# A change to a kernel

A Trainium2 kernel in raw Bass. Each change is traced through the code before it is run; then its result is given, and at the end why.

## The inputs

From the reference program:

~~~python
kernel_name = 'mk_decoder_preln_d1_seqx_r4_1a9427'
~~~

The reference program's inputs, by name, type and shape:

~~~text
x: float32 [8, 112, 256]
ctx_1024: float32 [8, 375, 256]
mask_Bx1xSxS2_ik1: int32 [8, 1, 112, 375]
L0_attn_Wq: float32 [256, 256]
L0_attn_bq: float32 [256]
L0_attn_Wk: float32 [256, 256]
L0_attn_bk: float32 [256]
L0_attn_Wv: float32 [256, 256]
L0_attn_bv: float32 [256]
L0_attn_Wo: float32 [256, 256]
L0_attn_bo: float32 [256]
L0_xattn_Wq: float32 [16, 16]
L0_xattn_Wk: float32 [16, 16]
L0_xattn_Wv: float32 [16, 16]
L0_xattn_Wo: float32 [256, 256]
L0_xattn_bo: float32 [256]
L0_ffn_norm_w: float32 [256]
L0_ffn_Wg: float32 [8, 256]
L0_ffn_Wq: float32 [256, 256]
L0_ffn_Wk: float32 [8, 256, 256]
L0_ffn_Wv: float32 [8, 256, 256]
L0_ffn_Wf: float32 [8, 256, 256]
L0_ffn_gnorm_w: float32 [256]
L0_ffn_Wo: float32 [256, 256]
~~~

## The kernel

This version passes the check below. Parts that the changes do not touch are left out, as marked.

~~~python
import concourse.bass as bass
from concourse import mybir
from contextlib import ExitStack
NB, S, D, NK = 8, 112, 256, 375
KC, NC3 = 125, 3
NE, NT = 8, 21
NSLOT = NT * 128
WC = 2 * 768
C_ID, C_LE, C_LC, C_GT, C_LT, C_BD, C_BD2, C_HM, C_PR, C_SL, C_TH, C_CB = (
    0, 128, 256, 384, 512, 640, 768, 896, 904, 968, 989, 996)
C_CE = C_CB + 112
C_CL = C_CE + 8
C_SB = C_CL + 1
C_N = C_SB + NT
CAP = NB * S
class Queue:
    def __init__(self, sem):
        self.sem, self.n, self.items = sem, 0, []
    def put(self, fn, *waits, sig=True):
        self.items.append((fn, [w for w in waits if w is not None], sig))
        if sig:
            self.n += 1
            return (self.sem, self.n)
        return None
    def dma(self, fn, sem, *waits):
        sem[1] += 16
        self.items.append((fn, [w for w in waits if w is not None], sem[0]))
        return (sem[0], sem[1])
    def play(self, eng):
        seen = {}
        for fn, waits, sig in self.items:
            for s, v in waits:
                if seen.get(id(s), 0) < v:
                    eng.wait_ge(s, v)
# ... lines 35 to 40 left out
def decoder_kernel(nc, x, ctx, ctxT, mask, wself, wos_d, bself, wxq, wxk, wxv, wxo, rows, wg, wmoe, wq_moe, wo_moe,
                   consts, out):
    f32, bf16, i32 = mybir.dt.float32, mybir.dt.bfloat16, mybir.dt.int32
    ALU, ACT, AX = mybir.AluOpType, mybir.ActivationFunctionType, mybir.AxisListType
    X = AX.X
    root = ExitStack()
    with root:
        def sbuf(stack, name, shape, dt=f32):
            return stack.enter_context(nc.sbuf_tensor(name, shape, dt))
        def semaphore(name):
            return root.enter_context(nc.semaphore(name))
        PE, DVE, ACTE, POOL, SP = (Queue(semaphore(n)) for n in ("q_pe", "q_dve", "q_act", "q_pool", "q_sp"))
        dsem = lambda name: [semaphore(name), 0]
        T = {}
        def W(*key):
            return T.get(key)
        ps = root.enter_context(nc.psum_tensor("ps", [128, 8, 512], f32))
        bank_free = {7: None}
        cst = sbuf(root, "cst", [128, C_N])
        xbo = sbuf(root, "xbo", [S, NB, D])
        y = sbuf(root, "y", [S, NB, D])
        wm = sbuf(root, "wm", [128, NE * WC])
        wqm = sbuf(root, "wqm", [128, 2, 256])
        wom = sbuf(root, "wom", [128, 2, 256])
        rw_sb = sbuf(root, "rw_sb", [S, 5, 256])
        pb = sbuf(root, "pb", [S, NB, NE])
        pc = sbuf(root, "pc", [S, NB, NE])
        mb = sbuf(root, "mb", [S, NB, NE])
        mk = sbuf(root, "mk", [S, 2, NB, NE])
        jk = sbuf(root, "jk", [S, 2, NB, NE])
        rs = sbuf(root, "rs", [S, NB, 4])
        tv = sbuf(root, "tv", [S, 2, NB])
        cum = sbuf(root, "cum", [128, NB + 1, NE])
        idf = sbuf(root, "idf", [S, 2, NB])
        idu = sbuf(root, "idu", [S, 2, NB], i32)
        idg = sbuf(root, "idg", [128, NT], i32)
        e8 = sbuf(root, "e8", [128, 6, NE])
        th = sbuf(root, "th", [128, NE, 7])
        stt = sbuf(root, "stt", [128, NB, NE])
        etf = sbuf(root, "etf", [128, 2, NT, NE])
        etr = sbuf(root, "etr", [128, 2, NT])
        st = sbuf(root, "st", [S, NB, 3, 12])
        epow = sbuf(root, "epow", [S, 1])
        zer = sbuf(root, "zer", [128, 256])
        rwt_ = sbuf(root, "rwt", [S, 2, NB])
        idx_ = sbuf(root, "idx", [S, 2, NB], i32)
        segc_ = sbuf(root, "segc", [128, NT])
        eti_ = sbuf(root, "eti", [1, NT], i32)
        one_ = sbuf(root, "one_", [S, 128])
        one8 = sbuf(root, "one8", [128, NE])
        ident = cst[:, C_ID:C_ID + 128]
        x2 = xbo
        xs_d = nc.dram_tensor("xs_d", [NE * CAP, 256], f32)
        o_d = nc.dram_tensor("o_d", [NSLOT, 256], f32)
        att = ExitStack()
        ws = sbuf(att, "ws", [128, 3, 2, 256])
# ... lines 97 to 119 left out
        PR = 4
# ... lines 121 to 127 left out
        yT = sbuf(att, "yT", [128, 2, 2, S])
        sq = sbuf(att, "sq", [S, D])
        x1 = sbuf(att, "x1", [S, 2, D])
        def load(name, dst, src, q=SP, *waits):
            T[name] = q.dma(lambda e: e.dma_start(dst, src), dsem("l_" + name), *waits)
        xr = x.rearrange("b s d -> s b d")
        load("x0", xbo[:, 0:2, :], xr[:, 0:2, :])
# ... lines 135 to 143 left out
        def load_mask(b):
            T["mki", b] = SP.dma(lambda e: e.dma_start(mki[:, b % 2, :], mask[b, 0, :, :]), d_mk[b % 2], W("mkb", b - 2))
        def load_ctx(b):
            T["cx", b] = SP.dma(lambda e: e.dma_start(cx[:, b % 3, :, 0:D], cxr[b]), d_cx[b % 3], W("pv", "c", b - 3))
            T["cxT", b] = SP.dma(lambda e: e.dma_start(cxT[:, b % 3, :, :], ctxT[b].rearrange("(t p) k -> p t k", p=128)),
                                 d_ct[b % 3], W("st", "c", b - 3))
# ... lines 150 to 153 left out
        load("wxv", bdv[:, :], wxv)
        load("wxo", wxo_s[:, :, :], wxo.rearrange("g p n -> p g n"))
        load("wos", wos[:, :, :], wos_d.rearrange("g p n -> p g n"))
        load("wg", wg_s[:, :, :], wg.rearrange("(t p) n -> p t n", p=128))
        load("x", xbo[:, 2:NB, :], xr[:, 2:NB, :])
        load_mask(1)
        load_ctx(1)
        load_ctx(2)
        T["zer"] = POOL.put(lambda e: e.memset(zer[:, :], 0.0))
        zsem = dsem("zsem")
        def clear(i, *waits):
            T["zero"] = SP.dma(lambda e: e.dma_start(
                xs_d[1024 * i:1024 * i + 1024, :].rearrange("(a p) d -> p a d", p=128),
                zer[:, :].unsqueeze(1).to_broadcast([128, 8, 256])), zsem, T["zer"], *waits)
        later = [lambda *w, i=i: clear(i, *w) for i in range(CAP // 128)]
        later += [lambda *w: load("wqm", wqm[:, :, :], wq_moe.rearrange("(t p) n -> p t n", p=128), SP, *w),
                  lambda *w: load("wom", wom[:, :, :], wo_moe.rearrange("(t p) n -> p t n", p=128), SP, *w)]
        later += [lambda *w, i=i: load(f"wm{i}", wm[:, i * WC:(i + 1) * WC].rearrange("p (t n) -> p t n", t=2),
                                       wmoe[i].rearrange("(t p) n -> p t n", p=128), SP, *w) for i in range(NE)]
        ACTE.put(lambda e: e.preload_act_table_set("natural_log_exp_and_others"), sig=False)
        T["epow"] = POOL.put(lambda e: e.memset(epow[:, :], -0.5))
        T["one8"] = POOL.put(lambda e: e.memset(one8[:, :], 1.0))
        T["e5"] = POOL.put(lambda e: e.memset(e8[:, 5, 0:1], 0.0))
        T["ones"] = POOL.put(lambda e: e.memset(one_[:, :], 1.0))
        T["vpad"] = POOL.put(lambda e: e.memset(va[:, :, D:D + 16], 0.0))
        T["cpad"] = POOL.put(lambda e: e.memset(cx[:, :, :, D:D + 16], 0.0))
        def mm(o, l, r, start, stop, *waits, sig=False):
            return PE.put(lambda e: e.matmul(o, l, r, start=start, stop=stop), *waits, sig=sig)
        def tr(o, i, n, *waits, sig=False):
            return PE.put(lambda e: e.transpose(o, i, ident[0:n, 0:n]), *waits, sig=sig)
        def ln_stats(src, b, j, *waits):
            v = st[:, b, j, :]
            a = DVE.put(lambda e: e.bn_stats(v[:, 0:6], src), *waits)
            a = DVE.put(lambda e: e.bn_aggr(v[:, 6:8], v[:, 0:6]), a)
            a = POOL.put(lambda e: e.tensor_scalar(v[:, 8:9], v[:, 7:8], 1e-5, None, ALU.add), a, T["epow"])
            return POOL.put(lambda e: e.tensor_tensor(v[:, 9:10], v[:, 8:9], epow[:, :], ALU.pow), a)
        def ln_apply(dst, src, b, j, *waits):
            v = st[:, b, j, :]
            return DVE.put(lambda e: e.tensor_scalar(dst, src, v[:, 6:7], v[:, 9:10], ALU.subtract, ALU.mult), *waits)
        def xn_stats(kind, b):
            src = xbo[:, b, :] if kind == "s" else x1[:, b % 2, :]
            T["xn_stats", kind, b] = ln_stats(src, b, 0 if kind == "s" else 1, (T["x0"] if b < 2 else T["x"]) if kind == "s" else T["x1", b])
        def make_xn(kind, b):
# ... lines 197 to 203 left out
            else:
                T["x1b", b] = POOL.put(lambda e: e.tensor_tensor(x2[:, b, :], x1[:, b % 2, :], rw_sb[:, 2, :], ALU.add),
                                       T["x1", b], T["xn", "c", b])
        def transpose2(key, src, dst, b, *waits, free=None):
            for t in range(2):
                a = tr(ps[:, 7, S * t:S * t + S], src[:, 128 * t:128 * t + 128], S, bank_free[7], T["ident"], *waits,
                       sig=t == 1)
            T[key + "_tr", b] = a
            r = ACTE.put(lambda e: e.activation(dst.rearrange("p t n -> p (t n)"), ps[:, 7, 0:2 * S], ACT.Copy), a,
                         free)
            bank_free[7] = r
            return r
        def make_xnT(kind, b):
            j = 0 if kind == "s" else 1
            T["xnT", kind, b] = transpose2("xnT" + kind, xn[:, j, :], xnT[:, j, :, :], b,
                                           T["xn", kind, b], free=W("xnT_used", kind, b - 1))
# ... lines 220 to 239 left out
        def make_qz(kind, b):
            k = (0 if kind == "s" else 2) + b % 2
            hm = hms if kind == "s" else hmq
            for t in range(2):
                src = qk[:, b % 2, t, :] if kind == "s" else qx[:, t, :]
                q = DVE if b < 2 and t == 0 else POOL
                T["qz", kind, b, t] = q.put(lambda e, src=src, t=t: e.tensor_tensor(
                    qz[:, k, t, :, :], src.unsqueeze(1).to_broadcast([128, 8, S]), hm[:, :, :], ALU.mult),
                    T["qk" if kind == "s" else "qx", b], T["hms"], W("st", kind, b - 2))
        def cross_q(b):
            for t in range(2):
                a = mm(ps[:, 7, S * t:S * t + S], bdq[:, :], xnT[:, 1, t, :], True, True, bank_free[7],
                       T["xnT", "c", b], T["bdq"], sig=t == 1)
            T["xnT_used", "c", b] = a
            r = ACTE.put(lambda e: e.activation(qx[:, :, :].rearrange("p t n -> p (t n)"), ps[:, 7, 0:2 * S], ACT.Copy),
                         a, W("qz", "c", b - 1, 0), W("qz", "c", b - 1, 1))
            T["qx", b] = bank_free[7] = r
        def mask_bias(b):
            T["mkb", b] = DVE.put(lambda e: e.tensor_scalar(mkb[:, b, :], mki[:, b % 2, :], 0.0, 1e20,
                                                            ALU.is_equal, ALU.mult), T["mki", b])
            if b + 2 < NB:
                load_mask(b + 2)
        def inverse_sums(kind, b):
            k = 0 if kind == "s" else 1
            a = DVE.put(lambda e: e.reciprocal(sm[:, k, :], mx[:, b, k, 1, :]), T["P", kind, b])
            T["smx", kind, b] = DVE.put(lambda e: e.tensor_copy(
                smx[:, k, :, :], sm[:, k, :].unsqueeze(2).to_broadcast([S, 16, 32])), a, W("rT_p", kind, b - 1))
# ... lines 267 to 274 left out
        def normed(kind, b):
            k = 0 if kind == "s" else 1
            r = DVE.put(lambda e: e.tensor_tensor(
                onT[:, k, :, :].rearrange("p t n -> p (t n)"), ps[:, 5 + k, 0:4 * S],
                rT[:, k, :, :].rearrange("p t n -> p (t n)"), ALU.mult), T["rT", kind, b], T["pv", kind, b],
                W("op", kind, b - 1))
            T["onT", kind, b] = bank_free[5 + k] = r
        def out_proj(kind, b):
            k = 0 if kind == "s" else 1
            for g in range(4):
                w = wos[:, g, :] if kind == "s" else fo[:, g, :]
                a = mm(ps[0:S, 7, 0:256], onT[:, k, g, :], w, g == 0, g == 3, bank_free[7], T["onT", kind, b],
                       T["fo"], T["wos"], sig=g == 3)
            T["op", kind, b] = a
            if kind == "s":
                r = DVE.put(lambda e: e.tensor_tensor(x1[:, b % 2, :], ps[0:S, 7, 0:256], xbo[:, b, :], ALU.add), a,
                            T["xbo", b], W("x1b", b - 2))
                T["x1", b] = bank_free[7] = r
            else:
                T["x2", b] = bank_free[7] = DVE.put(lambda e: e.tensor_tensor(
                    x2[:, b, :], ps[0:S, 7, 0:256], x2[:, b, :], ALU.add), a, T["x1b", b])
        def ffn_stats(b):
            T["ffn_stats", b] = ln_stats(x2[:, b, :], b, 2, T["x2", b])
        def ffn_norm1(b):
            T["xh", b] = ln_apply(y[:, b, :], x2[:, b, :], b, 2, T["ffn_stats", b])
            v = st[:, b, 2, :]
            a = ACTE.put(lambda e: e.activation(sq[:, :], y[:, b, :], ACT.Square, accum_out=v[:, 10:11]), T["xh", b],
                         W("sq", b - 1))
            T["sq", b] = a
            a = POOL.put(lambda e: e.tensor_scalar(v[:, 8:9], v[:, 10:11], 1.0 / D, 1e-5, ALU.mult, ALU.add), a)
            T["rr", b] = POOL.put(lambda e: e.tensor_tensor(v[:, 11:12], v[:, 8:9], epow[:, :], ALU.pow), a)
        def ffn_norm2(b):
            v = st[:, b, 2, :]
            T["y", b] = DVE.put(lambda e: e.scalar_tensor_tensor(y[:, b, :], y[:, b, :], v[:, 11:12], rw_sb[:, 3, :],
                                                                 ALU.mult, ALU.mult), T["rr", b], T["xh", b])
        def ffn_yT(b):
            T["yT", b] = transpose2("yT", y[:, b, :], yT[:, b % 2, :, :], b, T["y", b], free=W("yT_used", b - 2))
        def ffn_logits(b):
            for t in range(2):
                a = mm(ps[0:S, 7, 0:NE], yT[:, b % 2, t, :], wg_s[:, t, :], t == 0, t == 1, bank_free[7], T["yT", b],
                       T["wg"], sig=t == 1)
            T["yT_used", b] = a
            c = DVE.put(lambda e: e.tensor_reduce(rs[:, b, 0:1], ps[0:S, 7, 0:NE], axis=X, op=ALU.max, negate=True), a)
            T["pb", b] = bank_free[7] = ACTE.put(lambda e: e.activation(
                pb[:, b, :], ps[0:S, 7, 0:NE], ACT.Exp, bias=rs[:, b, 0:1], accum_out=rs[:, b, 1:2]), c)
            chains["r"] += route(b)
        def seq(fn, *waits):
            return DVE.put(fn, (DVE.sem, DVE.n), *waits)
        xsem = dsem("xsem")
        prio = cst[0:S, C_PR:C_PR + NE]
        def route(b):
            p, q = pb[:, b, :], pc[:, b, :]
            rv = lambda k: rs[:, b, k:k + 1]
            def step(fn, *waits):
                T["route", b] = DVE.put(fn, W("route", b), *waits)
                return T["route", b]
            def best(k):
                return [lambda: step(lambda e: e.tensor_reduce(tv[:, k, b:b + 1], p, axis=X, op=ALU.max)),
                        lambda: step(lambda e: e.scalar_tensor_tensor(q, p, tv[:, k, b:b + 1], prio, ALU.is_equal,
                                                                     ALU.mult)),
                        lambda: step(lambda e: e.tensor_reduce(rv(3), q, axis=X, op=ALU.max)),
                        lambda: step(lambda e: e.tensor_scalar(mk[:, k, b, :], q, rv(3), None, ALU.is_equal))]
            def both():
                T["mb", b] = step(lambda e: e.tensor_tensor(mb[:, b, :], mk[:, 0, b, :], mk[:, 1, b, :], ALU.add))
            def count():
                mm(ps[0:S, 7, 0:NE], cst[0:S, C_LT:C_LT + S], mb[:, b, :], True, True, T["mb", b], bank_free[7])
                a = mm(ps[:, 7, NE:2 * NE], one_[:, :], mb[:, b, :], True, True, T["ones"], sig=True)
                T["q", b] = step(lambda e: e.tensor_tensor(q, ps[0:S, 7, 0:NE], cum[0:S, b, :], ALU.add), a)
                T["cum", b + 1] = bank_free[7] = DVE.put(lambda e: e.tensor_tensor(
                    cum[:, b + 1, :], cum[:, b, :], ps[:, 7, NE:2 * NE], ALU.add))
            def slot(k):
                T["slot", b] = DVE.put(lambda e: e.tensor_tensor_reduce(
                    jk[:, k, b, :], q, mk[:, k, b, :], 1.0, 0.0, ALU.mult, ALU.add, idf[:, k, b:b + 1]), T["q", b])
            def scatter():
                T["idx", b] = DVE.put(lambda e: e.tensor_copy(idu[:, :, b], idf[:, :, b]), T["slot", b])
                for k in range(2):
                    T["xs_all"] = POOL.dma(lambda e, k=k: e.indirect_dma_start(
                        out=xs_d.ap(), out_offset=bass.IndirectOffsetOnAxis(ap=idu[:, k, b:b + 1], axis=0),
                        in_=y[:, b, :], in_offset=None), xsem, T["idx", b], T["y", b], T["zero"])
            wait = lambda: None
            return [wait, lambda: step(lambda e: e.reciprocal(rv(2), rv(1)), T["pb", b]),
                    lambda: step(lambda e: e.tensor_scalar(p, p, rv(2), None, ALU.mult)), *best(0),
                    lambda: step(lambda e: e.scalar_tensor_tensor(p, mk[:, 0, b, :], -4.0, p, ALU.mult, ALU.add)),
                    *best(1), both, wait, wait, count, wait, lambda: slot(0), lambda: slot(1), scatter]
        units = []
        EB, PB = 3, 2
# ... lines 361 to 425 left out
        def prologue(b):
            return [lambda: xn_stats("s", b), lambda: make_xn("s", b), lambda: make_xnT("s", b), lambda: self_qk(b),
                    lambda: (make_qz("s", b), self_v(b))]
        def middle(b):
            return [lambda: (out_proj("s", b), xn_stats("c", b)), lambda: make_xn("c", b),
                    lambda: make_xnT("c", b), lambda: cross_q(b), lambda: make_qz("c", b)]
        def epilogue(b):
            return [lambda: (out_proj("c", b), ffn_stats(b)), lambda: ffn_norm1(b), lambda: ffn_norm2(b),
                    lambda: ffn_yT(b), lambda: ffn_logits(b)]
        def combine():
            T["bdq_p"] = mm(ps[:, 7, 0:128], wxq_s[:, :], wxk_s[:, :], True, True, T["wxq"], T["wxk"], bank_free[7],
                            sig=True)
            T["bdq"] = DVE.put(lambda e: e.scalar_tensor_tensor(bdq[:, :], ps[:, 7, 0:128], -0.0625, cst[:, C_BD:C_BD + 128],
                                                                ALU.mult, ALU.mult), T["bdq_p"])
            for k in range(2):
                for g in (2 * k, 2 * k + 1):
                    a = mm(ps[:, 6 + k, 256 * (g % 2):256 * (g % 2) + 256], bdv[:, :], wxo_s[:, g, :], True, True,
                           T["wxv"], T["wxo"], T["bdq"], sig=True)
                T["fo"] = bank_free[6 + k] = DVE.put(lambda e, k=k: e.tensor_copy(
                    fo[:, 2 * k:2 * k + 2, :].rearrange("p t n -> p (t n)"), ps[:, 6 + k, :]), a)
# ... lines 446 to 452 left out
            T["cum", 0] = DVE.put(lambda e: e.tensor_copy(cum[:, 0, :], cst[:, C_CE:C_CE + NE]), T["cst"])
# ... lines 454 to 468 left out
        TL, VL, SL, NL = 2, 3, 3, 4
        def side_step(n):
            ready = [k for k in "pme" if chains[k] and n - ran[k] >= (2 if n > 11 else 1)]
            if ready:
                k = min(ready, key=lambda k: ran[k])
                chains[k].pop(0)()
                ran[k] = n
        def route_step():
            if chains["r"]:
                chains["r"].pop(0)()
        def need(k, *key):
            while key not in T:
                chains[k].pop(0)()
        def ended(n, f=None):
            if 0 <= n < len(units):
                kind, b, g = units[n]
                if g == (3 if kind == "s" else 15):
                    if f:
                        f(kind, b)
                    return kind, b
            return None
        for n in range(len(units) + NL + 1):
# ... lines 491 to 513 left out
            ended(n - SL, spread_sums)
            route_step()
            side_step(n)
            if n % 3 == 2 and later:
                later.pop(0)(T["E", n])
        for k in "pme":
            while chains[k]:
                chains[k].pop(0)()
                for i in range(4):
                    route_step()
        done_att = (ACTE.sem, ACTE.n), (PE.sem, PE.n), (POOL.sem, POOL.n), (DVE.sem, DVE.n)
        att.close()
        G = lambda name, shape, dt=f32: sbuf(root, name, shape, dt)
        RX, RV = 3, 4
        xs = G("xs", [128, RX, 256])
        xsT = G("xsT", [128, RX, 256])
        kq = G("kq", [128, 2, 512])
        sg = G("sg", [128, 2, 512])
        vv = G("vv", [128, RV, 256])
        u = G("u", [128, 2, 768])
        fm = G("fm", [128, 2, 256])
        ss = G("ss", [128, 2, 256])
        mc = G("mc", [128, RV, 128])
        tcm = G("tcm", [128, 2, 128])
        trm = G("trm", [128, 2, 128])
        pl = G("pl", [128, NT + 1])
        fl = G("fl", [128, 2, NT + 1])
        dc = G("dc", [128, 2, 512])
        ed = G("ed", [128, 2, 256])
# ... lines 543 to 565 left out
        idx, rwt, segc, eti = idx_, rwt_, segc_, eti_
        seg3 = sbuf(root, "seg3", [128, NT, 64])
        seq(lambda e: e.tensor_tensor(e8[:, 0, :], cum[:, NB, :], cum[:, 0, :], ALU.subtract))
        seq(lambda e: e.tensor_tensor(th[:, :, :], e8[:, 0, :].unsqueeze(2).to_broadcast([128, NE, 7]),
                                      cst[:, C_TH:C_TH + 7].unsqueeze(1).to_broadcast([128, NE, 7]), ALU.is_gt))
        seq(lambda e: e.tensor_reduce(e8[:, 1, :], th[:, :, :], axis=X, op=ALU.add))
        seq(lambda e: e.tensor_tensor_scan(e8[:, 3, :], one8[:, :], e8[:, 1, :], 0.0, ALU.mult, ALU.add), T["one8"])
        seq(lambda e: e.tensor_tensor(e8[:, 3, :], e8[:, 3, :], e8[:, 1, :], ALU.subtract))
        seq(lambda e: e.tensor_scalar(e8[:, 3, :], e8[:, 3, :], 128.0, None, ALU.mult))
        T["dl"] = seq(lambda e: e.tensor_tensor(e8[:, 4, :], e8[:, 3, :], cum[:, 0, :], ALU.subtract))
        seq(lambda e: e.tensor_tensor(e8[:, 5, 1:NE], e8[:, 4, 0:NE - 1], e8[:, 4, 1:NE], ALU.subtract), T["e5"])
        seq(lambda e: e.tensor_tensor(etf[:, 0, :, :], cst[:, C_SB:C_SB + NT].unsqueeze(2).to_broadcast([128, NT, NE]),
                                      e8[:, 3, :].unsqueeze(1).to_broadcast([128, NT, NE]), ALU.is_ge))
        seq(lambda e: e.tensor_tensor(etf[:, 1, :, :], etf[:, 0, :, :],
                                      e8[:, 5, :].unsqueeze(1).to_broadcast([128, NT, NE]), ALU.mult))
        seq(lambda e: e.tensor_reduce(etr[:, :, :], etf[:, :, :, :], axis=X, op=ALU.add))
        seq(lambda e: e.tensor_tensor(etr[:, 1, :], etr[:, 1, :], cst[:, C_SL:C_SL + NT], ALU.add))
        T["idg"] = seq(lambda e: e.tensor_scalar(idg[:, :], etr[:, 1, :], cst[:, C_CL:C_CL + 1], None, ALU.min))
        T["eti"] = DVE.put(lambda e: e.tensor_scalar(eti[:, :], etr[0:1, 0, :], float(WC), -float(WC), ALU.mult, ALU.add))
        seq(lambda e: e.tensor_tensor(stt[:, :, :], cum[:, 0:NB, :], e8[:, 4, :].unsqueeze(1).to_broadcast([128, NB, NE]),
                                      ALU.add))
        seq(lambda e: e.tensor_tensor(
            seg3[:, :, :], cst[:, C_SL:C_SL + NT].unsqueeze(2).to_broadcast([128, NT, 64]),
            stt[:, :, :].rearrange("p b n -> p (b n)").unsqueeze(1).to_broadcast([128, NT, 64]), ALU.is_ge), *done_att)
        T["segc"] = seq(lambda e: e.tensor_reduce(segc[:, :], seg3[:, :, :], axis=X, op=ALU.add))
        def token_slots():
            seq(lambda e: e.tensor_tensor(jk[:, :, :, :].rearrange("p k b n -> p (k b) n"),
# ... lines 593 to 596 left out
            T["idx"] = seq(lambda e: e.tensor_tensor(idx[:, :, :], idf[:, :, :], rwt[:, :, :], ALU.add))
# ... lines 598 to 604 left out
        v2 = lambda a: a.rearrange("p (h n) -> p h n", h=2)
        d_xs = [dsem(f"d_xs{i}") for i in range(RX)]
        def bankw(k):
            return bank_free.get(k)
        def g_load(t):
            T["xs", t] = POOL.dma(lambda e: e.indirect_dma_start(
                out=xs[:, t % RX, :], out_offset=None, in_=xs_d.ap(),
                in_offset=bass.IndirectOffsetOnAxis(ap=idg[:, t:t + 1], axis=0)), d_xs[t % RX],
                T["xs_all"], W("xsT_p", t - RX), T["z1"], T["idg"])
        def g_x(t):
            for i in range(2):
                a = tr(ps[:, 4, 128 * i:128 * i + 128], xs[:, t % RX, 128 * i:128 * i + 128], 128, T["xs", t],
                       bankw(4), sig=i == 1)
            T["xsT_p", t] = a
            T["xsT", t] = bank_free[4] = ACTE.put(lambda e: e.activation(xsT[:, t % 2, :], ps[:, 4, 0:256], ACT.Copy),
                                                  a, W("proj", t - 2), T["z1"])
            if t + RX < NT:
                g_load(t + RX)
        def g_proj(t):
            def dyn(o, i, lo, n, start, stop):
                def f(e):
                    off = e.snap(regs[t], min_val=0, max_val=(NE - 1) * WC)
                    return e.matmul(o, xsT[:, t % 2, 128 * i:128 * i + 128],
                                    wm[:, bass.ds(off + (i * 768 + lo), n)], start=start, stop=stop)
                return f
            for i in range(2):
                PE.put(dyn(ps[:, t % 2, 0:256], i, 0, 256, i == 0, i == 1), bankw(t % 2), T["xsT", t],
                       *(T[f"wm{n}"] for n in range(NE)), sig=False)
            for i in range(2):
                a = mm(ps[:, t % 2, 256:512], xsT[:, t % 2, 128 * i:128 * i + 128], wqm[:, i, :], i == 0, i == 1,
                       T["wqm"], sig=i == 1)
            T["pkq", t] = a
            for i in range(2):
                a = PE.put(dyn(ps[:, 2, 0:512], i, 256, 512, i == 0, i == 1), bankw(2), sig=i == 1)
            T["proj", t] = a
        def g_softplus(t):
            r = t % 2
            ACTE.put(lambda e: e.activation(u[:, r, 0:512], ps[:, r, :], ACT.Abs), T["pkq", t], W("g8", t - 2),
                     T["z1"], T["g_all"])
            a = ACTE.put(lambda e: e.activation(u[:, r, 512:768], ps[:, 2, 256:512], ACT.Abs), T["proj", t])
            T["vv", t] = ACTE.put(lambda e: e.activation(vv[:, t % RV, :], ps[:, 2, 0:256], ACT.Copy),
                                  W("ov", t - RV), W("h_p", t - RV))
            a = ACTE.put(lambda e: e.activation(u[:, r, :], u[:, r, :], ACT.Exp, scale=-1.0), a)
            T["u", t] = ACTE.put(lambda e: e.activation(u[:, r, :], u[:, r, :], ACT.Ln, bias=1.0), a)
        def g_logsig(t):
            r = t % 2
            T["ls", t] = DVE.put(lambda e: e.scalar_tensor_tensor(sg[:, r, :], ps[:, r, :], 0.0, u[:, r, 0:512],
                                                                  ALU.min, ALU.subtract), T["u", t], W("kq", t - 2),
                                 T["z1"])
            T["g8", t] = bank_free[2] = DVE.put(lambda e: e.scalar_tensor_tensor(
                fm[:, r, :], ps[:, 2, 256:512], 0.0, u[:, r, 512:768], ALU.min, ALU.subtract), T["vv", t],
                W("G", t - 2), W("ss0", t - 2))
        def g_sig(t):
            r = t % 2
            T["sg", t] = ACTE.put(lambda e: e.activation(sg[:, r, :], sg[:, r, :], ACT.Exp), T["ls", t])
            c = T["ss0", t] = ACTE.put(lambda e: e.activation(ss[:, r, :], fm[:, r, :], ACT.Exp, scale=0.125),
                                       T["g8", t], W("si", t - 2), W("srem", t - 2))
            T["ss", t] = POOL.put(lambda e: e.tensor_scalar(ss[:, r, :], ss[:, r, :], -1.0, 1.0, ALU.mult, ALU.add), c)
        def g_kq(t):
            r = t % 2
            T["kq", t] = bank_free[r] = DVE.put(lambda e: e.tensor_tensor(kq[:, r, :], ps[:, r, :], sg[:, r, :],
                                                                         ALU.mult), T["sg", t],
                                                W("kqT_p", t - 2), W("h_p", t - 2))
        def g_mask(t):
            r = t % 2
            a = tr(ps[:, 7, 0:128], segc[:, t:t + 1].to_broadcast([128, 128]), 128, T["segc"], bankw(7), sig=True)
            row, col = ps[:, 7, 0:128], segc[:, t:t + 1]
            DVE.put(lambda e: e.scalar_tensor_tensor(mc[:, t % RV, :], row, col, le, ALU.is_equal, ALU.mult), a,
                    W("G", t - RV), W("am", t - RV), W("tm", t - RV), T["z1"])
            DVE.put(lambda e: e.scalar_tensor_tensor(tcm[:, r, :], row, col, lc, ALU.is_equal, ALU.mult), W("G", t - 2))
            T["msk", t] = DVE.put(lambda e: e.scalar_tensor_tensor(trm[:, r, :], row, col, gt, ALU.is_equal, ALU.mult))
            c = T["pl", t] = bank_free[7] = DVE.put(lambda e: e.tensor_copy(pl[:, t + 1:t + 2], ps[:, 7, 127:128]),
                                                    T["z5"])
            DVE.put(lambda e: e.tensor_tensor(fl[:, 0, t:t + 1], col, pl[:, t:t + 1], ALU.is_equal), T["pl", t - 1], c)
            T["fl", t] = DVE.put(lambda e: e.tensor_tensor(fl[:, 1, t:t + 1], col, pl[:, t + 1:t + 2], ALU.is_equal))
        def g_kqT(t):
            r = t % 2
            for i in range(4):
                a = tr(ps[:, 3, 128 * i:128 * i + 128], kq[:, r, 128 * i:128 * i + 128], 128, T["kq", t], bankw(3),
                       sig=i == 3)
            T["kqT_p", t] = a
            c = ACTE.put(lambda e: e.activation(qT[:, r, :, :].rearrange("p a n -> p (a n)"), ps[:, 3, 256:512],
                                                ACT.Copy), a, W("p2", t - 2), W("at", t - 2))
            for hb in range(2):
                c = ACTE.put(lambda e, hb=hb: e.activation(
                    ktz[64 * hb:64 * hb + 64, r, hb:4:2, :], v2(ps[64 * hb:64 * hb + 64, 3, 0:256]), ACT.Copy))
            T["kqT", t] = bank_free[3] = c
        def g_decay(t):
            r = t % 2
            mm(ps[:, 4, 0:256], tcm[:, r, :], fm[:, r, :], True, True, T["msk", t], T["g8", t], bankw(4))
            a = mm(ps[:, 4, 256:512], mc[:, t % RV, :], fm[:, r, :], True, True, sig=True)
            b = mm(ps[:, 5, 0:256], trm[:, r, :], fm[:, r, :], True, True, bankw(5), sig=True)
# ... lines 697 to 809 left out
            T["od", t] = SP.dma(lambda e: e.dma_start(o_d[128 * t:128 * t + 128, :], oo[:, r, :]), osem[r], c)
# ... lines 811 to 830 left out
        def f_gather(b):
            for k in range(2):
                T["ga", b] = POOL.dma(lambda e, k=k: e.indirect_dma_start(
                    out=fin[:, b % 4, k, :], out_offset=None, in_=o_d.ap(),
                    in_offset=bass.IndirectOffsetOnAxis(ap=idx[:, k, b:b + 1], axis=0)), gsem[b % 4],
                    T["od", NT - 1], T["od", NT - 2], T["idx"], W("fs", b - 4))
# ... lines 837 to 854 left out
        def f_out(b):
            k0 = 2 + b % 2
            for i in range(2):
                a = mm(ps[0:S, k0, 0:256], fT[:, b % 2, i, :], wom[:, i, :], i == 0, i == 1, T["fT", b], T["wom"],
                       bankw(k0), sig=i == 1)
            T["fo2", b] = a
            c = bank_free[k0] = DVE.put(lambda e: e.tensor_tensor(x2[:, b, :], x2[:, b, :], ps[0:S, k0, 0:256],
                                                                  ALU.add), a)
            T["done"] = SP.dma(lambda e: e.dma_start(out[b], x2[:, b, :]), d_out, c)
        for n in range(NB + 3):
            for f, b in ((f_gather, n), (f_sum, n - 1), (f_norm, n - 2), (f_out, n - 3)):
                if 0 <= b < NB:
                    f(b)
        SP.put(lambda e: e.nop(), T["done"], T["zero"], T["xs_all"], T["od", NT - 1], T["od", NT - 2], sig=False)
        blk = root.enter_context(nc.Block())
        @blk.sync
        def _(e):
            SP.play(e)
        @blk.tensor
        def _(e):
            regs.extend(e.alloc_register(f"expert{t}") for t in range(NT))
            PE.play(e)
        @blk.vector
        def _(e):
            DVE.play(e)
        @blk.scalar
        def _(e):
            ACTE.play(e)
        @blk.gpsimd
        def _(e):
            POOL.play(e)
def constants():
# ... lines 887 to 895 left out
    c[:, C_BD2:C_BD2 + 128] = j // 64 == i // 64
    c[:, C_HM:C_HM + 8] = j // 16 == np.arange(8)[None, :]
    c[:, C_PR:C_PR + 64] = 8 - np.arange(64)[None, :] % 8
    c[:, C_SL:C_SL + 21] = 128 * np.arange(21)[None, :] + j
    c[:, C_TH:C_TH + 7] = 128 * np.arange(7)[None, :]
    c[:, C_CB:C_CB + 112] = np.where(i[:, 0:112] > j, -1e30, 0.0)
    c[:, C_CE:C_CE + 8] = CAP * np.arange(8)[None, :]
    c[:, C_SB:C_SB + 21] = 128 * np.arange(21)[None, :]
    c[:, C_CL] = NE * CAP - 128 + np.arange(128)
    return c
def kernel(**inputs):
    import numpy as np
    import concourse.bacc as bacc
    from concourse.bass_utils import run_bass_kernel_spmd
    g = {k: np.asarray(v) for k, v in inputs.items()}
    c = np.ascontiguousarray
    ffn = np.concatenate([g["L0_ffn_Wk"].transpose(0, 2, 1), g["L0_ffn_Wv"].transpose(0, 2, 1),
                          g["L0_ffn_Wf"].transpose(0, 2, 1)], axis=2)
    def head_rows(w):
        r = np.zeros((4, 4, 32, 256), w.dtype)
        r[:, :, 0:16, :] = w.reshape(4, 4, 16, 256)
        return r.reshape(4, 128, 256)
    wxv = np.zeros((128, 128), g["L0_xattn_Wv"].dtype)
    for j in range(0, 128, 32):
        wxv[j:j + 16, j:j + 16] = g["L0_xattn_Wv"]
    arrays = {
        "x": g["x"], "ctx": g["ctx_1024"], "ctxT": g["ctx_1024"].transpose(0, 2, 1), "mask": g["mask_Bx1xSxS2_ik1"],
        "wself": np.stack([g["L0_attn_Wq"], g["L0_attn_Wk"], g["L0_attn_Wv"]]),
        "wos": head_rows(g["L0_attn_Wo"]),
        "bself": np.stack([g["L0_attn_bq"][0:128], g["L0_attn_bq"][128:], g["L0_attn_bk"][0:128],
                           g["L0_attn_bk"][128:]], axis=1),
        "wxq": np.tile(g["L0_xattn_Wq"], (1, 8)), "wxk": np.tile(g["L0_xattn_Wk"], (1, 8)),
        "wxv": wxv, "wxo": head_rows(g["L0_xattn_Wo"].T),
        "rows": np.concatenate([g["L0_attn_bv"], g["L0_attn_bo"], g["L0_xattn_bo"], g["L0_ffn_norm_w"],
                                g["L0_ffn_gnorm_w"]]),
        "wg": g["L0_ffn_Wg"].T, "wmoe": ffn, "wq_moe": g["L0_ffn_Wq"].T, "wo_moe": g["L0_ffn_Wo"].T,
        "consts": constants(),
    }
    arrays = {"in_" + k: c(v) for k, v in arrays.items()}
    nc = bacc.Bacc("TRN2", target_bir_lowering=False, num_devices=1)
    args = [nc.dram_tensor(k, a.shape, mybir.dt.from_np(a.dtype), kind="ExternalInput").ap() for k, a in arrays.items()]
    args.append(nc.dram_tensor("out0", (NB, S, D), mybir.dt.float32, kind="ExternalOutput").ap())
    decoder_kernel(nc, *args)
    r = run_bass_kernel_spmd(nc, [arrays], core_ids=[0])
    return r.results[0]["out0"]
~~~

## The check

Each version is built for the chip and then run in the instruction-level simulator with its race detector on. The run must end, and the outputs must be finite and agree with the reference within bounds. A version can fail by a data race, a semaphore race, a deadlock, NaN or inf, wrong values, a read of memory that it has not written, or a refusal by the build. The simulator fills memory that was never written with NaN and refuses most reads of bytes that still belong to an earlier tile.

## Change 1, to the kernel above

~~~diff
--- before.py
+++ after.py
@@ -9,8 +9,7 @@
 C_ID, C_LE, C_LC, C_GT, C_LT, C_BD, C_BD2, C_HM, C_PR, C_SL, C_TH, C_CB = (
     0, 128, 256, 384, 512, 640, 768, 896, 904, 968, 989, 996)
 C_CE = C_CB + 112
-C_CL = C_CE + 8
-C_SB = C_CL + 1
+C_SB = C_CE + 8
 C_N = C_SB + NT
 CAP = NB * S
 class Queue:
@@ -58,7 +57,7 @@
         bank_free = {7: None}
         cst = sbuf(root, "cst", [128, C_N])
         xbo = sbuf(root, "xbo", [S, NB, D])
-        y = sbuf(root, "y", [S, NB, D])
+        y = sbuf(root, "y", [S, 3, 2 * D])
         wm = sbuf(root, "wm", [128, NE * WC])
         wqm = sbuf(root, "wqm", [128, 2, 256])
         wom = sbuf(root, "wom", [128, 2, 256])
@@ -74,14 +73,14 @@
         idf = sbuf(root, "idf", [S, 2, NB])
         idu = sbuf(root, "idu", [S, 2, NB], i32)
         idg = sbuf(root, "idg", [128, NT], i32)
-        e8 = sbuf(root, "e8", [128, 6, NE])
+        e8 = sbuf(root, "e8", [128, 7, NE])
         th = sbuf(root, "th", [128, NE, 7])
         stt = sbuf(root, "stt", [128, NB, NE])
-        etf = sbuf(root, "etf", [128, 2, NT, NE])
-        etr = sbuf(root, "etr", [128, 2, NT])
+        etf = sbuf(root, "etf", [128, 3, NT, NE])
+        etr = sbuf(root, "etr", [128, 3, NT])
         st = sbuf(root, "st", [S, NB, 3, 12])
         epow = sbuf(root, "epow", [S, 1])
-        zer = sbuf(root, "zer", [128, 256])
+        zer = sbuf(root, "zer", [128, 2 * D])
         rwt_ = sbuf(root, "rwt", [S, 2, NB])
         idx_ = sbuf(root, "idx", [S, 2, NB], i32)
         segc_ = sbuf(root, "segc", [128, NT])
@@ -90,7 +89,7 @@
         one8 = sbuf(root, "one8", [128, NE])
         ident = cst[:, C_ID:C_ID + 128]
         x2 = xbo
-        xs_d = nc.dram_tensor("xs_d", [NE * CAP, 256], f32)
+        xs_d = nc.dram_tensor("xs_d", [NE * CAP + 1, 2 * D], f32)
         o_d = nc.dram_tensor("o_d", [NSLOT, 256], f32)
         att = ExitStack()
         ws = sbuf(att, "ws", [128, 3, 2, 256])
@@ -161,13 +160,14 @@
         load_ctx(2)
         T["zer"] = POOL.put(lambda e: e.memset(zer[:, :], 0.0))
         zsem = dsem("zsem")
+        T["zero"] = SP.dma(lambda e: e.dma_start(xs_d[NE * CAP:NE * CAP + 1, :], zer[0:1, :]), zsem, T["zer"])
         def clear(i, *waits):
             T["zero"] = SP.dma(lambda e: e.dma_start(
-                xs_d[1024 * i:1024 * i + 1024, :].rearrange("(a p) d -> p a d", p=128),
-                zer[:, :].unsqueeze(1).to_broadcast([128, 8, 256])), zsem, T["zer"], *waits)
-        later = [lambda *w, i=i: clear(i, *w) for i in range(CAP // 128)]
-        later += [lambda *w: load("wqm", wqm[:, :, :], wq_moe.rearrange("(t p) n -> p t n", p=128), SP, *w),
-                  lambda *w: load("wom", wom[:, :, :], wo_moe.rearrange("(t p) n -> p t n", p=128), SP, *w)]
+                xs_d[512 * i:512 * i + 512, :].rearrange("(a p) d -> p a d", p=128),
+                zer[:, :].unsqueeze(1).to_broadcast([128, 4, 2 * D])), zsem, T["zer"], *waits)
+        later = [lambda *w, i=i: clear(i, *w) for i in range(NE * CAP // 512)]
+        load("wqm", wqm[:, :, :], wq_moe.rearrange("(t p) n -> p t n", p=128))
+        later += [lambda *w: load("wom", wom[:, :, :], wo_moe.rearrange("(t p) n -> p t n", p=128), SP, *w)]
         later += [lambda *w, i=i: load(f"wm{i}", wm[:, i * WC:(i + 1) * WC].rearrange("p (t n) -> p t n", t=2),
                                        wmoe[i].rearrange("(t p) n -> p t n", p=128), SP, *w) for i in range(NE)]
         ACTE.put(lambda e: e.preload_act_table_set("natural_log_exp_and_others"), sig=False)
@@ -296,31 +296,47 @@
         def ffn_stats(b):
             T["ffn_stats", b] = ln_stats(x2[:, b, :], b, 2, T["x2", b])
         def ffn_norm1(b):
-            T["xh", b] = ln_apply(y[:, b, :], x2[:, b, :], b, 2, T["ffn_stats", b])
+            T["xh", b] = ln_apply(y[:, b % 3, 0:D], x2[:, b, :], b, 2, T["ffn_stats", b], W("sc", b - 3))
             v = st[:, b, 2, :]
-            a = ACTE.put(lambda e: e.activation(sq[:, :], y[:, b, :], ACT.Square, accum_out=v[:, 10:11]), T["xh", b],
-                         W("sq", b - 1))
+            a = ACTE.put(lambda e: e.activation(sq[:, :], y[:, b % 3, 0:D], ACT.Square, accum_out=v[:, 10:11]), T["xh", b],
+                         W("q", b - 1))
             T["sq", b] = a
             a = POOL.put(lambda e: e.tensor_scalar(v[:, 8:9], v[:, 10:11], 1.0 / D, 1e-5, ALU.mult, ALU.add), a)
             T["rr", b] = POOL.put(lambda e: e.tensor_tensor(v[:, 11:12], v[:, 8:9], epow[:, :], ALU.pow), a)
         def ffn_norm2(b):
             v = st[:, b, 2, :]
-            T["y", b] = DVE.put(lambda e: e.scalar_tensor_tensor(y[:, b, :], y[:, b, :], v[:, 11:12], rw_sb[:, 3, :],
+            T["y", b] = DVE.put(lambda e: e.scalar_tensor_tensor(y[:, b % 3, 0:D], y[:, b % 3, 0:D], v[:, 11:12], rw_sb[:, 3, :],
                                                                  ALU.mult, ALU.mult), T["rr", b], T["xh", b])
         def ffn_yT(b):
-            T["yT", b] = transpose2("yT", y[:, b, :], yT[:, b % 2, :, :], b, T["y", b], free=W("yT_used", b - 2))
+            T["yT", b] = transpose2("yT", y[:, b % 3, 0:D], yT[:, b % 2, :, :], b, T["y", b], free=W("yT_used", b - 2))
         def ffn_logits(b):
             for t in range(2):
                 a = mm(ps[0:S, 7, 0:NE], yT[:, b % 2, t, :], wg_s[:, t, :], t == 0, t == 1, bank_free[7], T["yT", b],
                        T["wg"], sig=t == 1)
-            T["yT_used", b] = a
-            c = DVE.put(lambda e: e.tensor_reduce(rs[:, b, 0:1], ps[0:S, 7, 0:NE], axis=X, op=ALU.max, negate=True), a)
-            T["pb", b] = bank_free[7] = ACTE.put(lambda e: e.activation(
+            for t in range(2):
+                T["yT_used", b] = mm(ps[0:S, 7, 256:512], yT[:, b % 2, t, :], wqm[:, t, :], t == 0, t == 1, T["wqm"],
+                                     sig=t == 1)
+            c = DVE.put(lambda e: e.tensor_reduce(rs[:, b, 0:1], ps[0:S, 7, 0:NE], axis=X, op=ALU.max, negate=True),
+                        T["yT_used", b])
+            T["pb", b] = ACTE.put(lambda e: e.activation(
                 pb[:, b, :], ps[0:S, 7, 0:NE], ACT.Exp, bias=rs[:, b, 0:1], accum_out=rs[:, b, 1:2]), c)
+            bank_free[7] = ACTE.put(lambda e: e.activation(y[:, b % 3, D:2 * D], ps[0:S, 7, 256:512], ACT.Copy),
+                                    T["yT_used", b])
+            a = ACTE.put(lambda e: e.activation(sq[:, :], ps[0:S, 7, 256:512], ACT.Abs), W("sq", b), W("q", b - 1))
+            bank_free[7] = a
+            a = ACTE.put(lambda e: e.activation(sq[:, :], sq[:, :], ACT.Exp, scale=-1.0), a)
+            T["q1", b] = ACTE.put(lambda e: e.activation(sq[:, :], sq[:, :], ACT.Ln, bias=1.0), a)
             chains["r"] += route(b)
+        def ffn_q1(b):
+            a = DVE.put(lambda e: e.scalar_tensor_tensor(sq[:, :], y[:, b % 3, D:2 * D], 0.0, sq[:, :], ALU.min,
+                                                         ALU.subtract), T["q1", b])
+            T["q2", b] = ACTE.put(lambda e: e.activation(sq[:, :], sq[:, :], ACT.Exp), a)
+        def ffn_q2(b):
+            T["q", b] = DVE.put(lambda e: e.tensor_tensor(y[:, b % 3, D:2 * D], y[:, b % 3, D:2 * D], sq[:, :],
+                                                          ALU.mult), T["q2", b])
         def seq(fn, *waits):
             return DVE.put(fn, (DVE.sem, DVE.n), *waits)
-        xsem = dsem("xsem")
+        xsem = [dsem(f"xsem{i}") for i in range(3)]
         prio = cst[0:S, C_PR:C_PR + NE]
         def route(b):
             p, q = pb[:, b, :], pc[:, b, :]
@@ -348,9 +364,9 @@
             def scatter():
                 T["idx", b] = DVE.put(lambda e: e.tensor_copy(idu[:, :, b], idf[:, :, b]), T["slot", b])
                 for k in range(2):
-                    T["xs_all"] = POOL.dma(lambda e, k=k: e.indirect_dma_start(
+                    T["sc", b] = POOL.dma(lambda e, k=k: e.indirect_dma_start(
                         out=xs_d.ap(), out_offset=bass.IndirectOffsetOnAxis(ap=idu[:, k, b:b + 1], axis=0),
-                        in_=y[:, b, :], in_offset=None), xsem, T["idx", b], T["y", b], T["zero"])
+                        in_=y[:, b % 3, :], in_offset=None), xsem[b % 3], T["idx", b], T["y", b], T["q", b], T["zero"])
             wait = lambda: None
             return [wait, lambda: step(lambda e: e.reciprocal(rv(2), rv(1)), T["pb", b]),
                     lambda: step(lambda e: e.tensor_scalar(p, p, rv(2), None, ALU.mult)), *best(0),
@@ -431,7 +447,7 @@
                     lambda: make_xnT("c", b), lambda: cross_q(b), lambda: make_qz("c", b)]
         def epilogue(b):
             return [lambda: (out_proj("c", b), ffn_stats(b)), lambda: ffn_norm1(b), lambda: ffn_norm2(b),
-                    lambda: ffn_yT(b), lambda: ffn_logits(b)]
+                    lambda: ffn_yT(b), lambda: ffn_logits(b), lambda: ffn_q1(b), lambda: ffn_q2(b)]
         def combine():
             T["bdq_p"] = mm(ps[:, 7, 0:128], wxq_s[:, :], wxk_s[:, :], True, True, T["wxq"], T["wxk"], bank_free[7],
                             sig=True)
@@ -514,7 +530,7 @@
             ended(n - SL, spread_sums)
             route_step()
             side_step(n)
-            if n % 3 == 2 and later:
+            if (n % 2 == 1 or n > 30) and later:
                 later.pop(0)(T["E", n])
         for k in "pme":
             while chains[k]:
@@ -524,13 +540,13 @@
         done_att = (ACTE.sem, ACTE.n), (PE.sem, PE.n), (POOL.sem, POOL.n), (DVE.sem, DVE.n)
         att.close()
         G = lambda name, shape, dt=f32: sbuf(root, name, shape, dt)
-        RX, RV = 3, 4
-        xs = G("xs", [128, RX, 256])
+        RX, RV = 4, 4
+        xs = G("xs", [128, RX, 512])
         xsT = G("xsT", [128, RX, 256])
-        kq = G("kq", [128, 2, 512])
-        sg = G("sg", [128, 2, 512])
+        kq = G("kq", [128, 2, 256])
+        sg = G("sg", [128, 2, 256])
         vv = G("vv", [128, RV, 256])
-        u = G("u", [128, 2, 768])
+        u = G("u", [128, 2, 512])
         fm = G("fm", [128, 2, 256])
         ss = G("ss", [128, 2, 256])
         mc = G("mc", [128, RV, 128])
@@ -574,13 +590,17 @@
         seq(lambda e: e.tensor_scalar(e8[:, 3, :], e8[:, 3, :], 128.0, None, ALU.mult))
         T["dl"] = seq(lambda e: e.tensor_tensor(e8[:, 4, :], e8[:, 3, :], cum[:, 0, :], ALU.subtract))
         seq(lambda e: e.tensor_tensor(e8[:, 5, 1:NE], e8[:, 4, 0:NE - 1], e8[:, 4, 1:NE], ALU.subtract), T["e5"])
+        DVE.put(lambda e: e.tensor_copy(e8[:, 6, 0:1], cum[:, NB, 0:1]))
+        DVE.put(lambda e: e.tensor_tensor(e8[:, 6, 1:NE], cum[:, NB, 1:NE], cum[:, NB, 0:NE - 1], ALU.subtract))
         seq(lambda e: e.tensor_tensor(etf[:, 0, :, :], cst[:, C_SB:C_SB + NT].unsqueeze(2).to_broadcast([128, NT, NE]),
                                       e8[:, 3, :].unsqueeze(1).to_broadcast([128, NT, NE]), ALU.is_ge))
-        seq(lambda e: e.tensor_tensor(etf[:, 1, :, :], etf[:, 0, :, :],
-                                      e8[:, 5, :].unsqueeze(1).to_broadcast([128, NT, NE]), ALU.mult))
+        seq(lambda e: e.tensor_tensor(etf[:, 1:3, :, :], etf[:, 0, :, :].unsqueeze(1).to_broadcast([128, 2, NT, NE]),
+                                      e8[:, 5:7, :].unsqueeze(2).to_broadcast([128, 2, NT, NE]), ALU.mult))
         seq(lambda e: e.tensor_reduce(etr[:, :, :], etf[:, :, :, :], axis=X, op=ALU.add))
         seq(lambda e: e.tensor_tensor(etr[:, 1, :], etr[:, 1, :], cst[:, C_SL:C_SL + NT], ALU.add))
-        T["idg"] = seq(lambda e: e.tensor_scalar(idg[:, :], etr[:, 1, :], cst[:, C_CL:C_CL + 1], None, ALU.min))
+        seq(lambda e: e.tensor_tensor(etr[:, 2, :], etr[:, 1, :], etr[:, 2, :], ALU.is_ge))
+        seq(lambda e: e.scalar_tensor_tensor(etr[:, 1, :], etr[:, 2, :], 2.0 * NE * CAP, etr[:, 1, :], ALU.mult, ALU.add))
+        T["idg"] = seq(lambda e: e.tensor_scalar(idg[:, :], etr[:, 1, :], float(NE * CAP), None, ALU.min))
         T["eti"] = DVE.put(lambda e: e.tensor_scalar(eti[:, :], etr[0:1, 0, :], float(WC), -float(WC), ALU.mult, ALU.add))
         seq(lambda e: e.tensor_tensor(stt[:, :, :], cum[:, 0:NB, :], e8[:, 4, :].unsqueeze(1).to_broadcast([128, NB, NE]),
                                       ALU.add))
@@ -610,7 +630,7 @@
             T["xs", t] = POOL.dma(lambda e: e.indirect_dma_start(
                 out=xs[:, t % RX, :], out_offset=None, in_=xs_d.ap(),
                 in_offset=bass.IndirectOffsetOnAxis(ap=idg[:, t:t + 1], axis=0)), d_xs[t % RX],
-                T["xs_all"], W("xsT_p", t - RX), T["z1"], T["idg"])
+                *(T["sc", b] for b in range(NB - 3, NB)), W("kqT_p", t - RX), T["z1"], T["idg"], T["zero"])
         def g_x(t):
             for i in range(2):
                 a = tr(ps[:, 4, 128 * i:128 * i + 128], xs[:, t % RX, 128 * i:128 * i + 128], 128, T["xs", t],
@@ -618,8 +638,6 @@
             T["xsT_p", t] = a
             T["xsT", t] = bank_free[4] = ACTE.put(lambda e: e.activation(xsT[:, t % 2, :], ps[:, 4, 0:256], ACT.Copy),
                                                   a, W("proj", t - 2), T["z1"])
-            if t + RX < NT:
-                g_load(t + RX)
         def g_proj(t):
             def dyn(o, i, lo, n, start, stop):
                 def f(e):
@@ -628,31 +646,28 @@
                                     wm[:, bass.ds(off + (i * 768 + lo), n)], start=start, stop=stop)
                 return f
             for i in range(2):
-                PE.put(dyn(ps[:, t % 2, 0:256], i, 0, 256, i == 0, i == 1), bankw(t % 2), T["xsT", t],
-                       *(T[f"wm{n}"] for n in range(NE)), sig=False)
-            for i in range(2):
-                a = mm(ps[:, t % 2, 256:512], xsT[:, t % 2, 128 * i:128 * i + 128], wqm[:, i, :], i == 0, i == 1,
-                       T["wqm"], sig=i == 1)
+                a = PE.put(dyn(ps[:, t % 2, 0:256], i, 0, 256, i == 0, i == 1), bankw(t % 2), T["xsT", t],
+                           *(T[f"wm{n}"] for n in range(NE)), sig=i == 1)
             T["pkq", t] = a
             for i in range(2):
                 a = PE.put(dyn(ps[:, 2, 0:512], i, 256, 512, i == 0, i == 1), bankw(2), sig=i == 1)
             T["proj", t] = a
         def g_softplus(t):
             r = t % 2
-            ACTE.put(lambda e: e.activation(u[:, r, 0:512], ps[:, r, :], ACT.Abs), T["pkq", t], W("g8", t - 2),
+            ACTE.put(lambda e: e.activation(u[:, r, 0:256], ps[:, r, 0:256], ACT.Abs), T["pkq", t], W("g8", t - 2),
                      T["z1"], T["g_all"])
-            a = ACTE.put(lambda e: e.activation(u[:, r, 512:768], ps[:, 2, 256:512], ACT.Abs), T["proj", t])
+            a = ACTE.put(lambda e: e.activation(u[:, r, 256:512], ps[:, 2, 256:512], ACT.Abs), T["proj", t])
             T["vv", t] = ACTE.put(lambda e: e.activation(vv[:, t % RV, :], ps[:, 2, 0:256], ACT.Copy),
                                   W("ov", t - RV), W("h_p", t - RV))
             a = ACTE.put(lambda e: e.activation(u[:, r, :], u[:, r, :], ACT.Exp, scale=-1.0), a)
             T["u", t] = ACTE.put(lambda e: e.activation(u[:, r, :], u[:, r, :], ACT.Ln, bias=1.0), a)
         def g_logsig(t):
             r = t % 2
-            T["ls", t] = DVE.put(lambda e: e.scalar_tensor_tensor(sg[:, r, :], ps[:, r, :], 0.0, u[:, r, 0:512],
+            T["ls", t] = DVE.put(lambda e: e.scalar_tensor_tensor(sg[:, r, :], ps[:, r, 0:256], 0.0, u[:, r, 0:256],
                                                                   ALU.min, ALU.subtract), T["u", t], W("kq", t - 2),
                                  T["z1"])
             T["g8", t] = bank_free[2] = DVE.put(lambda e: e.scalar_tensor_tensor(
-                fm[:, r, :], ps[:, 2, 256:512], 0.0, u[:, r, 512:768], ALU.min, ALU.subtract), T["vv", t],
+                fm[:, r, :], ps[:, 2, 256:512], 0.0, u[:, r, 256:512], ALU.min, ALU.subtract), T["vv", t],
                 W("G", t - 2), W("ss0", t - 2))
         def g_sig(t):
             r = t % 2
@@ -662,7 +677,7 @@
             T["ss", t] = POOL.put(lambda e: e.tensor_scalar(ss[:, r, :], ss[:, r, :], -1.0, 1.0, ALU.mult, ALU.add), c)
         def g_kq(t):
             r = t % 2
-            T["kq", t] = bank_free[r] = DVE.put(lambda e: e.tensor_tensor(kq[:, r, :], ps[:, r, :], sg[:, r, :],
+            T["kq", t] = bank_free[r] = DVE.put(lambda e: e.tensor_tensor(kq[:, r, :], ps[:, r, 0:256], sg[:, r, :],
                                                                          ALU.mult), T["sg", t],
                                                 W("kqT_p", t - 2), W("h_p", t - 2))
         def g_mask(t):
@@ -680,9 +695,11 @@
         def g_kqT(t):
             r = t % 2
             for i in range(4):
-                a = tr(ps[:, 3, 128 * i:128 * i + 128], kq[:, r, 128 * i:128 * i + 128], 128, T["kq", t], bankw(3),
-                       sig=i == 3)
+                src = kq[:, r, 128 * i:128 * i + 128] if i < 2 else xs[:, t % RX, 128 * i:128 * i + 128]
+                a = tr(ps[:, 3, 128 * i:128 * i + 128], src, 128, T["kq", t], bankw(3), sig=i == 3)
             T["kqT_p", t] = a
+            if t + RX < NT:
+                g_load(t + RX)
             c = ACTE.put(lambda e: e.activation(qT[:, r, :, :].rearrange("p a n -> p (a n)"), ps[:, 3, 256:512],
                                                 ACT.Copy), a, W("p2", t - 2), W("at", t - 2))
             for hb in range(2):
@@ -865,7 +882,8 @@
             for f, b in ((f_gather, n), (f_sum, n - 1), (f_norm, n - 2), (f_out, n - 3)):
                 if 0 <= b < NB:
                     f(b)
-        SP.put(lambda e: e.nop(), T["done"], T["zero"], T["xs_all"], T["od", NT - 1], T["od", NT - 2], sig=False)
+        SP.put(lambda e: e.nop(), T["done"], T["zero"], *(T["sc", b] for b in range(NB - 3, NB)), T["od", NT - 1],
+               T["od", NT - 2], sig=False)
         blk = root.enter_context(nc.Block())
         @blk.sync
         def _(e):
@@ -901,7 +919,6 @@
     c[:, C_CB:C_CB + 112] = np.where(i[:, 0:112] > j, -1e30, 0.0)
     c[:, C_CE:C_CE + 8] = CAP * np.arange(8)[None, :]
     c[:, C_SB:C_SB + 21] = 128 * np.arange(21)[None, :]
-    c[:, C_CL] = NE * CAP - 128 + np.arange(128)
     return c
 def kernel(**inputs):
     import numpy as np
~~~

### Trace

**Step 1. The diff in order.**
- `C_CL` and its column go; `C_SB` moves down one.
- `y` becomes [S, 3, 512]. `zer` becomes [128, 512]. `e8` gets 7 rows. `etf`/`etr` get 3 planes. `xs_d` becomes [7169, 512].
- Zeroing: one DMA for row 7168, then 512-row clears on `zsem`. `wqm` is loaded early.
- `ffn_*`: slot `b % 3`, a q product into bank 7 columns 256:512, Abs/Exp/Ln in `sq`, new `ffn_q1` and `ffn_q2`, and keys `"q1"`, `"q2"`, `"q"`.
- `scatter`: `xsem[b % 3]`, key `"sc"`. The epilogue has 7 steps.
- MoE phase: RX is 4, `xs` is 512 wide, `kq`/`sg`/`u` are narrower, `idg` is rebuilt, `g_load` moves into `g_kqT`, and the q product leaves `g_proj`.

**Step 2. Space.** Per partition in root: y 8192→6144, zer +1024, e8 +32, etf +672, etr +84, cst -4, which nets -240 bytes. After `att.close()`: xs +5120, xsT +1024, kq -2048, sg -2048, u -2048, which nets 0. Neither total grows.

**Step 3. Clears.** `NE * CAP // 512` = 7168/512 = 14, covering rows 0..7167, and the extra DMA covers row 7168. Source `[128, 4, 512]` matches destination `(a p)` with a=4. Pops fall at n = 1, 3, ..., 27 for the clears, 29 for `wom` and 31..38 for `wm0..7`. Is `T["E", 1]` present? The old code took `T["E", 2]` at n=2, so E is keyed by the current trip. The unit lines are left out, and nothing printed sets n=1 apart.

**Step 4. Can a `zsem` wait be met by a mixture of increments?** `T["zero"]` is read when `scatter` is built. Each batch has 4 + 16 = 20 units, so epilogue(0) starts near n=20 at the earliest, and its scatter is the 20th route entry. That is past n=27, so the value is the final 15·16 = 240, which needs every clear complete. That count cannot be met partially.

**Step 5. Bank 7 in `ffn_logits`.** The logits group (columns 0:8) is finished before the q group starts. The Trainium skill's PSUM page says the start flag clears bits over the bank, not data, so the finished logits stay. PE writes land in issue order. The DVE reduce waits for `T["yT_used", b]`, after both groups, so it does not meet a PE write in the bank. ACT Exp waits for `c`, then Copy and Abs follow on ACT. `bank_free[7]` ends as Abs, the last reader. Shapes: yT [128, 112] and wqm [128, 256] give [112, 256], 1 KiB inside the bank.

**Step 6. The scratch `sq`.** Square(b) waits `W("q", b - 1)`. Abs waits for `W("sq", b)`. Exp waits for Abs and Ln waits for Exp. `ffn_q1` waits for `T["q1", b]`, its ACT Exp waits for the DVE result, and `ffn_q2` waits for `T["q2", b]`. The value is q·exp(min(q,0) − ln(1+exp(−|q|))) = q·sigmoid(q), as before. The y upper half comes from an ACT Copy ahead of Ln, so the wait on Ln's count covers it.

**Step 7. Is `"q"` a name already taken?** Yes: `count()` sets `T["q", b] = step(...)`, and `ffn_q2` sets the same key. In route(b), `count` is entry 16 of 20 and `scatter` is entry 20. `ffn_q1` and `ffn_q2` follow logits on chain e. With one side step per trip and three chains, they come roughly 2 to 6 trips later, before entry 16 at two route steps per trip. In the final drain four route entries run after each pop, so `ffn_q2` comes after 8 entries. The count tick then replaces the q2 tick. Both are DVE semaphore values and the count tick is higher. VectorE's queue is strict FIFO per the Trainium skill, and each instruction increments at completion, so the higher value includes q2. `slot` gets its own count tick. The scatter wait therefore covers both; the collision is harmless in this order. For `W("q", b - 1)` in `ffn_norm1(b)`, chain e has already run `ffn_q2(b - 1)`, so either value covers it.

**Step 8. Three y slots.** `ffn_norm1(3)` writes slot 0 and needs `W("sc", 0)` present at build time. Norm1(3) is about 60 trips after norm1(0); scatter(0) is built 20 route entries after logits(0). Route makes 20 entries per batch against 20 trips, so no backlog grows. The side chains need 6+5+7 = 18 steps per 20 trips. For b=7, `sc(4)` is likewise well behind. PE's read of the old slot precedes the out_proj matmuls that `x2(b)` waits for. The ACT Copy into the upper half follows xh(b) through y, yT and PE, so it too is behind `sc(b-3)`.

**Step 9. `xsem`.** The two DMAs of one b add 32, and the wait uses the full value. Batch b+3's DMAs wait for y(b+3), behind xh(b+3), which waits for sc(b). Gathers wait for sc 5, 6 and 7, the final counts of sems 2, 0 and 1, so all eight batches are included. `T["sc", 7]` requires the route chain to be drained before `g_load`; the draining lines are left out, and the older code needed it for `cum[:, NB, :]`.

**Step 10. Indices.** Row = 128t + j + E·CAP − start(E), by the telescoping of e8[5]. e8[6] telescopes to cum[NB, E], the end row of expert E. If row ≥ end, 14336 is added and the minimum gives 7168, the zeroed row, in bounds of 7169. All values are exact in fp32. Empty experts share a start and telescope to the later one. The two e8[6] writes have no wait, but earlier `seq` steps completed `cum`, and the next `seq` waits for both.

**Step 11. Operand legality.** The `etf[:, 1:3]` multiply has three free dims (2, 21, 8) besides the partition; the skill names three 3-D patterns for this layout, and its SBUF page puts partitions in a separate channel count. Output planes 1..2 do not overlap input plane 0.

**Step 12. MoE pipeline.** `g_kqT` transposes kq[0:256], then xs[256:512], into bank 3. PE already waited for `T["xs", t]` in `g_x`. `g_load(t + 4)` waits for `W("kqT_p", t)`, set just above it, so both xs readers are done and each `d_xs` semaphore has one load in flight. For t=16 it loads 20, the last. Lines 811 to 830, which start the first loads and set stage lags, are left out, as are other possible users of `kq` and `y`. Bank r is written, read and released over 0:256 only. `u` and `sg` keep their waits on g8 and kq.

**Step 13. Weighing.** No fault follows from printed lines. The riskiest access is the scatter reading the upper half of y under the doubly used key `"q"`; `T["idx", b], T["y", b], T["q", b], T["zero"]` closes it because the surviving value is the later DVE tick. Residual doubt lies in the omitted schedule lines. The forecast is a pass.

Verdict before the run: it passes the check (chance of passing: 83 in 100).

### Result

The version passed the check.

## Why change 1 passed

A near version failed with a data race:

~~~text
PsumBankConflict: PSUM bank conflict (core 0): DVE READ(ps) and the earlier PE WRITE(ps) both use PSUM bank 7, partitions 0-31, and nothing orders them: the earlier instruction is PE instruction #512 and engine DVE is only synchronized with PE instructions through #510.
Prior Instruction I-827 :  PE Matmult out=[dt.float32@ps_set+3840:[[4096, 112], [1, 256]]] in=[dt.float32@wqm_set+256:[[512, 128], [1, 256]], dt.float32@yT_set+112:[[448, 128], [1, 112]]] start_tensor_calc=False stop_tensor_calc=True tile_size=(128, 128) tile_position=(0, 0)  update:S[q_pe]++1
[cut]
~~~

From that version to this one (the hunks that bear on the fault; 5 others are left out):

~~~diff
--- before.py
+++ after.py
@@ -312,5 +317,6 @@
                 T["yT_used", b] = mm(ps[0:S, 7, 256:512], yT[:, b % 2, t, :], wqm[:, t, :], t == 0, t == 1, T["wqm"],
                                      sig=t == 1)
-            c = DVE.put(lambda e: e.tensor_reduce(rs[:, b, 0:1], ps[0:S, 7, 0:NE], axis=X, op=ALU.max, negate=True), a)
+            c = DVE.put(lambda e: e.tensor_reduce(rs[:, b, 0:1], ps[0:S, 7, 0:NE], axis=X, op=ALU.max, negate=True),
+                        T["yT_used", b])
             T["pb", b] = ACTE.put(lambda e: e.activation(
                 pb[:, b, :], ps[0:S, 7, 0:NE], ACT.Exp, bias=rs[:, b, 0:1], accum_out=rs[:, b, 1:2]), c)
~~~

The easiest place to break is bank 7 in `ffn_logits`. Two PE groups now share it: logits in columns 0:8, then the q product in `ps[0:S, 7, 256:512]`. The logits are final after the first group, but PE is still writing the bank.

The reduce that reads `ps[0:S, 7, 0:NE]` waits for `T["yT_used", b]`, the signal of the last q matmul. The ACT Exp waits for `c`, and Copy and Abs follow. `bank_free[7]` ends at Abs, the last reader.

The near version gave the reduce `a`, the last logits matmul. Its message shows DVE synchronised through PE #510 while #512 writes `ps_set+3840`. That is 7·512 + 256, with `wqm_set+256`, so it is the t=1 q matmul. The DVE reader's line is cut, but #510, two PE instructions before #512, fits the last logits matmul, and the reduce is the DVE reader that waited for that matmul.

The deciding rule is in the message and in the Trainium skill's PSUM page: a bank and 32-partition quadrant must be guarded as a whole, disjoint columns included. The page reports a hardware error and wrong data for this pairing on trn2. This kernel on a chip: not run.

The trace in hindsight. Step 5 decided it: the reduce waits "after both groups, so it does not meet a PE write in the bank". Recounted and right: -240 and 0 bytes, 14 clears plus one giving 240, 20 route entries with `count` 16th, and 18 side steps per batch. Step 13 ranked the doubly used `"q"` key as riskiest, while the near version broke at the bank 7 wait that step 5 had closed. Steps 3, 4, 7, 8, 9 and 12 leaned on left-out lines: the setting of `T["E", 1]`, the unit schedule, the drain of the route chain and the first `g_load` calls. The pass settles those for this build in the simulator.

To carry over. When a second matmul group is added to a PSUM bank whose first result is read by another engine, check that the reader waits for the last matmul into that bank and quadrant, or that the second group waits for the reader, even where the columns are disjoint.
